# A change to a kernel

A Trainium2 kernel in Tile. Each change is traced through the code before it is run; then its result is given, and at the end why.

## The reference

~~~python
import numpy as np
import jax
import jax.numpy as jnp
def _softmax(x, axis=-1):
    return jax.nn.softmax(x, axis=axis)
def _gelu(x):
    return jax.nn.gelu(x, approximate=True)
def _silu(x):
    return jax.nn.silu(x)
def _sigmoid(x):
    return jax.nn.sigmoid(x)
def _layernorm(x, axis=-1, eps=1e-05):
    m = jnp.mean(x, axis=axis, keepdims=True)
    v = jnp.var(x, axis=axis, keepdims=True)
    return (x - m) / jnp.sqrt(v + eps)
def _scatter_add(tgt, idx, src, axis=0):
    return tgt.at[idx].add(src)
def _segment_sum(src, seg, n):
    return jax.ops.segment_sum(src, seg, n)
kernel_name = 'mk_recurrent_d1_jaxref_r4_e15d0d'
def setup_inputs(seed: int=0):
    np.random.seed(seed)
    _w = jnp.asarray
    def _L0_attn_setup():
        import jax, jax.numpy as jnp
        import numpy as np
        import math
        N_EMBD = 256
        N_HEAD = 16
        HEAD_DIM = N_EMBD // N_HEAD
        BLOCK_SIZE = 512
        ROPE_BASE = 10000.0
        B, T = (4, 512)
        def _rope_cache(n_pos):
            theta = 1.0 / ROPE_BASE ** (jnp.arange(0, HEAD_DIM, 2, dtype=jnp.float32) / HEAD_DIM)
            idx_theta = jnp.arange(n_pos, dtype=jnp.float32)[:, None] * theta[None, :]
            return (jnp.cos(idx_theta), jnp.sin(idx_theta))
        def _apply_rope(x):
            cos, sin = _rope_cache(x.shape[1])
            cos = cos[None, :, None, :]
            sin = sin[None, :, None, :]
            xs = x.reshape(*x.shape[:-1], HEAD_DIM // 2, 2)
            x0, x1 = (xs[..., 0], xs[..., 1])
            out = jnp.stack([x0 * cos - x1 * sin, x1 * cos + x0 * sin], axis=-1)
            return out.reshape(x.shape)
        key = jax.random.key(seed)
        ks = jax.random.split(key, 5)
        x = jax.random.normal(ks[0], (B, T, N_EMBD), dtype=jnp.float32)
        s1 = 1.0 / math.sqrt(N_EMBD)
        W_attn = jax.random.uniform(ks[1], (N_EMBD, 3 * N_EMBD), jnp.float32, -s1, s1)
        b_attn = jax.random.uniform(ks[2], (3 * N_EMBD,), jnp.float32, -s1, s1)
        W_proj = jax.random.uniform(ks[3], (N_EMBD, N_EMBD), jnp.float32, -s1, s1)
        b_proj = jax.random.uniform(ks[4], (N_EMBD,), jnp.float32, -s1, s1)
        return {'x': x, 'W_attn': W_attn, 'b_attn': b_attn, 'W_proj': W_proj, 'b_proj': b_proj}
    _L0_attn_in = _L0_attn_setup()
    def _L0_ffn_setup():
        import jax, jax.numpy as jnp
        import numpy as np
        DIM = 256
        HIDDEN = 768
        SCALE = 1.0 / 127.0
        def _dequant(w_int, dtype):
            return w_int.astype(dtype) * jnp.asarray(SCALE, dtype)
        key = jax.random.key(seed)
        k_x, k_g, k_u, k_d = jax.random.split(key, 4)
        x = jax.random.normal(k_x, (4, 512, DIM), dtype=jnp.float32)
        w_gate = jax.random.randint(k_g, (HIDDEN, DIM), -127, 128, dtype=jnp.int32)
        w_up = jax.random.randint(k_u, (HIDDEN, DIM), -127, 128, dtype=jnp.int32)
        w_down = jax.random.randint(k_d, (DIM, HIDDEN), -127, 128, dtype=jnp.int32)
        return {'x': x, 'w_gate': w_gate, 'w_up': w_up, 'w_down': w_down}
    _L0_ffn_in = _L0_ffn_setup()
    _d = {'L0_attn_x': _L0_attn_in['x'], 'L0_attn_W_attn': _L0_attn_in['W_attn'], 'L0_attn_b_attn': _L0_attn_in['b_attn'], 'L0_attn_W_proj': _L0_attn_in['W_proj'], 'L0_attn_b_proj': _L0_attn_in['b_proj'], 'L0_ffn_w_gate': _L0_ffn_in['w_gate'], 'L0_ffn_w_up': _L0_ffn_in['w_up'], 'L0_ffn_w_down': _L0_ffn_in['w_down']}
    _x0 = _d['L0_attn_x']
    _d['L0_attn_x'] = jax.random.normal(jax.random.fold_in(jax.random.key(seed), 1), (8, 1024, 256), dtype=_x0.dtype)
    del _x0
    return _d
def reference(L0_attn_x, L0_attn_W_attn, L0_attn_b_attn, L0_attn_W_proj, L0_attn_b_proj, L0_ffn_w_gate, L0_ffn_w_up, L0_ffn_w_down):
    def _L0_attn_ref(x, W_attn, b_attn, W_proj, b_proj):
        import jax, jax.numpy as jnp
        import numpy as np
        import math
        N_EMBD = 256
        N_HEAD = 16
        HEAD_DIM = N_EMBD // N_HEAD
        BLOCK_SIZE = 512
        ROPE_BASE = 10000.0
        B, T = (4, 512)
        def _rope_cache(n_pos):
            theta = 1.0 / ROPE_BASE ** (jnp.arange(0, HEAD_DIM, 2, dtype=jnp.float32) / HEAD_DIM)
            idx_theta = jnp.arange(n_pos, dtype=jnp.float32)[:, None] * theta[None, :]
            return (jnp.cos(idx_theta), jnp.sin(idx_theta))
        def _apply_rope(x):
            cos, sin = _rope_cache(x.shape[1])
            cos = cos[None, :, None, :]
            sin = sin[None, :, None, :]
            xs = x.reshape(*x.shape[:-1], HEAD_DIM // 2, 2)
            x0, x1 = (xs[..., 0], xs[..., 1])
            out = jnp.stack([x0 * cos - x1 * sin, x1 * cos + x0 * sin], axis=-1)
            return out.reshape(x.shape)
        Bx, Tx, C = x.shape
        qkv = jnp.einsum('btc,cd->btd', x, W_attn) + b_attn
        q, k, v = jnp.split(qkv, 3, axis=2)
        q = q.reshape(Bx, Tx, N_HEAD, HEAD_DIM).transpose(0, 2, 1, 3)
        k = k.reshape(Bx, Tx, N_HEAD, HEAD_DIM).transpose(0, 2, 1, 3)
        v = v.reshape(Bx, Tx, N_HEAD, HEAD_DIM).transpose(0, 2, 1, 3)
        q = _apply_rope(q)
        k = _apply_rope(k)
        scale = 1.0 / math.sqrt(HEAD_DIM)
        att = jnp.einsum('bhqd,bhkd->bhqk', q, k) * scale
        causal = jnp.tril(jnp.ones((Tx, Tx), dtype=bool))
        att = jnp.where(causal[None, None], att, -jnp.inf)
        att = jax.nn.softmax(att, axis=-1)
        y = jnp.einsum('bhqk,bhkd->bhqd', att, v)
        y = y.transpose(0, 2, 1, 3).reshape(Bx, Tx, C)
        return jnp.einsum('btc,cd->btd', y, W_proj) + b_proj
    def _L0_ffn_ref(x, w_gate, w_up, w_down):
        import jax, jax.numpy as jnp
        import numpy as np
        DIM = 256
        HIDDEN = 768
        SCALE = 1.0 / 127.0
        def _dequant(w_int, dtype):
            return w_int.astype(dtype) * jnp.asarray(SCALE, dtype)
        wg = _dequant(w_gate, x.dtype)
        wu = _dequant(w_up, x.dtype)
        wd = _dequant(w_down, x.dtype)
        gate = jnp.einsum('bsd,hd->bsh', x, wg)
        up = jnp.einsum('bsd,hd->bsh', x, wu)
        h = jax.nn.silu(gate) * up
        return jnp.einsum('bsh,dh->bsd', h, wd)
    x = L0_attn_x
    xn = _layernorm(x, axis=-1)
    s = _L0_attn_ref(xn, L0_attn_W_attn, L0_attn_b_attn, L0_attn_W_proj, L0_attn_b_proj)
    g = _silu(_L0_ffn_ref(xn, L0_ffn_w_gate, L0_ffn_w_up, L0_ffn_w_down))
    x = x + s * g
    return x
_drawn_inputs = setup_inputs
def setup_inputs(seed=0):
    import zlib
    import numpy as np
    out = dict(_drawn_inputs(seed))
    spreads = {}
    factors = {}
    for name, (base, spread) in spreads.items():
        noise = np.random.default_rng([zlib.crc32(name.encode()), seed]).standard_normal(out[name].shape)
        drawn = base * np.exp(spread * noise) if base else spread * noise
        out[name] = jnp.asarray(drawn.astype(out[name].dtype))
    for name, factor in factors.items():
        out[name] = (out[name] * factor).astype(out[name].dtype)
    return out
~~~

## The kernel

This version passes the check below. Lines that stand in the diff are not repeated here, as marked.

~~~python
from contextlib import ExitStack
import concourse.bass as bass
import concourse.tile as tile
from concourse import mybir
from concourse.bass import ts
from concourse.masks import make_identity
from concourse._compat import with_exitstack
F32 = mybir.dt.float32
F32R = mybir.dt.float32r
BF16 = mybir.dt.bfloat16
I32 = mybir.dt.int32
AF = mybir.ActivationFunctionType
ALU = mybir.AluOpType
AX = mybir.AxisListType
P = 128
HEADS = 16
HD = 16
SLOT = 32
VS = HD + 1
GROUPS = HEADS // 4
HALF = 512
PARTS = 4 * HD
ROWS = PARTS + 2
QSCALE = 1.0 / 127.0
LN_EPS = 1e-5
ROPE_BASE = 10000.0
MASKED = -1e30
@with_exitstack
def gated_block_kernel(ctx: ExitStack, tc: tile.TileContext, x, wqk, wv, bv, wp, bp, wg, wu, wd, rope, out):
    nc = tc.nc
    NB, S, C = x.shape
    NT = S // P
    CC = C // P
    HID = wg.shape[1]
    HC = HID // P
    QK = wqk.shape[1]
    QT = HALF // P
    ctx.enter_context(tc.manual_schedule())
    const = ctx.enter_context(tc.tile_pool(name="const", bufs=1))
    xpool = ctx.enter_context(tc.tile_pool(name="xpool", bufs=1))
# ... lines 41 to 64 stand in the diff
    bqk_sb = const.tile([P, QK // P], F32, name="bqk_sb")
    wv_sb = const.tile([P, CC, C], F32, name="wv_sb")
    bv_sb = const.tile([P, C], F32, name="bv_sb")
    wp_sb = const.tile([P, CC, C], F32, name="wp_sb")
    bp_sb = const.tile([P, C], F32, name="bp_sb")
# ... lines 70 to 82 stand in the diff
        cs = sp.tile([P, 2, QK // 2], F32, name="cs")
        nc.sync.dma_start(out=raw, in_=wqk.rearrange("(c p) n -> p c n", p=P))
        nc.scalar.dma_start(out=cs, in_=rope.partition_broadcast(P))
        nc.scalar.dma_start(out=wv_sb, in_=wv.rearrange("(c p) n -> p c n", p=P))
        nc.scalar.dma_start(out=bv_sb, in_=bv.partition_broadcast(P))
        ints = []
        for w, w_sb, name in ((wg, wg_sb, "wgi"), (wu, wu_sb, "wui"), (wd, wd_sb, "wdi")):
            wi = sp.tile([P, *w_sb.shape[1:]], I32, name=name)
            nc.sync.dma_start(out=wi, in_=w.rearrange("(c p) n -> p c n", p=P))
            ints.append((w_sb, wi))
        nc.scalar.dma_start(out=wp_sb, in_=wp.rearrange("(c p) n -> p c n", p=P))
        nc.scalar.dma_start(out=bp_sb, in_=bp.partition_broadcast(P))
        brow = sp.tile([P, QK], F32, name="brow")
        for c in range(CC + 1):
            src = raw[:, c, :].rearrange("p (n two) -> p n two", two=2)
            dst = (wqk_sb[:, c, :] if c < CC else brow).rearrange("p (n two) -> p n two", two=2)
            t0 = sp.tile([P, QK // 2], F32, tag="t0", name=f"t0_{c}")
            t1 = sp.tile([P, QK // 2], F32, tag="t1", name=f"t1_{c}")
            nc.vector.tensor_tensor(dst[:, :, 0], src[:, :, 0], cs[:, 0, :], ALU.mult)
            nc.vector.tensor_tensor(t0, src[:, :, 1], cs[:, 1, :], ALU.mult)
            nc.vector.tensor_tensor(dst[:, :, 0], dst[:, :, 0], t0, ALU.subtract)
# ... lines 104 to 239 stand in the diff
        def weights(self, half, kb, pair):
            lo = max(0, kb * P - half * HALF)
            pw = ps_tile(f"pw_{self.name}_{half}_{kb}_{pair}")
            for i in range(2):
# ... lines 244 to 251 stand in the diff
            e = pe.tile([P, 2, HALF], F32, tag="e", name=f"e_{self.name}_{half}_{kb}_{pair}")
            nc.scalar.activation(e[:, :, lo:], pw[:, :, lo:], AF.Exp)
            if kb * P >= half * HALF:
                nc.gpsimd.affine_select(
                    out=e[:, :, lo : lo + P],
                    in_=e[:, :, lo : lo + P],
                    pattern=[[0, 2], [1, P]],
                    compare_op=ALU.is_ge,
                    fill=0.0,
                    base=0,
# ... lines 262 to 268 stand in the diff
                self.av = ps_av.tile([P, HALF], F32, tag="av", name=f"av_{self.name}_{half}")
            for j in range(4):
# ... lines 271 to 277 stand in the diff
                )
# ... lines 279 to 411 stand in the diff
    import numpy as np
    import concourse.bacc as bacc
    from concourse.bass_utils import run_bass_kernel_spmd
    x = np.ascontiguousarray(L0_attn_x)
    W, bias = np.asarray(L0_attn_W_attn), np.asarray(L0_attn_b_attn)
    C = W.shape[0]
    wqk = np.zeros((C + P, 2 * C), np.float32)
    wqk[:C] = W[:, : 2 * C]
    wqk[C] = bias[: 2 * C]
    theta = np.float32(1.0) / np.float32(ROPE_BASE) ** (np.arange(0, HD, 2, dtype=np.float32) / np.float32(HD))
    angle = np.arange(HEADS, dtype=np.float32)[:, None] * theta[None, :]
    rope = np.zeros((2, 2, HEADS, HD // 2), np.float32)
    rope[0] = np.cos(angle)
    rope[1] = np.sin(angle)
    rope[:, 0] *= np.float32(HD**-0.5)
    arrays = {
        "x": x,
        "wqk": wqk,
        "wv": np.ascontiguousarray(W[:, 2 * C :]),
        "bv": np.ascontiguousarray(bias[2 * C :]),
        "wp": np.ascontiguousarray(L0_attn_W_proj),
        "bp": np.ascontiguousarray(L0_attn_b_proj),
        "wg": np.ascontiguousarray(np.asarray(L0_ffn_w_gate).T),
        "wu": np.ascontiguousarray(np.asarray(L0_ffn_w_up).T),
        "wd": np.ascontiguousarray(np.asarray(L0_ffn_w_down).T),
        "rope": rope.reshape(2, HEADS * HD),
    }
    nc = bacc.Bacc("TRN2", target_bir_lowering=False, num_devices=1, dynamic_dma_scratch_size=2048)
    args = [
        nc.dram_tensor(f"in_{name}", a.shape, mybir.dt.from_np(a.dtype), kind="ExternalInput").ap()
        for name, a in arrays.items()
    ]
    args.append(nc.dram_tensor("out_0", x.shape, F32, kind="ExternalOutput").ap())
    with tile.TileContext(nc) as tc:
        gated_block_kernel(tc, *args)
    r = run_bass_kernel_spmd(nc, [{f"in_{name}": a for name, a in arrays.items()}], core_ids=[0])
    return r.results[0]["out_0"]
~~~

## The check

Each version is built for the chip and then run in the instruction-level simulator with its race detector on. The run must end, and the outputs must be finite and agree with the reference within bounds. A version can fail by a data race, a semaphore race, a deadlock, NaN or inf, wrong values, a read of memory that it has not written, or a refusal by the build. The simulator fills memory that was never written with NaN and refuses most reads of bytes that still belong to an earlier tile. Tile gives a tile its slot at its first write; tiles of one tag take their slots in the order in which the code first writes them, while other ready work may be reordered; a deadlock over slots is found when the kernel is built.

## Change 1, to the kernel above

~~~diff
--- before.py
+++ after.py
@@ -41,24 +41,20 @@
     ps = ctx.enter_context(tc.tile_pool(name="ps", bufs=3, space=bass.MemoryType.PSUM))
     ps_av = ctx.enter_context(tc.tile_pool(name="ps_av", bufs=2, space=bass.MemoryType.PSUM))
     dram = ctx.enter_context(tc.tile_pool(name="dram", bufs=2, space=bass.MemoryType.DRAM))
-    def ps_tile(name):
-        return ps.tile([P, 2, HALF], F32, tag="ps", name=name)
-    def load_x(b):
-        t = xpool.tile([P, NT, C], F32, tag="x", name=f"x_{b}")
-        nc.sync.dma_start(out=t, in_=x[b].rearrange("(t p) d -> p t d", p=P))
-        return t
-    xs = {0: load_x(0)}
     ident = const.tile([P, P], F32, name="ident")
     make_identity(nc, ident)
-    ident_b = const.tile([P, P], BF16, name="ident_b")
-    make_identity(nc, ident_b)
-    mask_q = const.tile([P, P], BF16, name="mask_q")
+    mask_q = const.tile([P, S], BF16, name="mask_q")
     nc.gpsimd.memset(mask_q, 0.0)
     nc.gpsimd.affine_select(
-        out=mask_q, in_=mask_q, pattern=[[-1, P]], compare_op=ALU.is_ge, fill=MASKED, base=0, channel_multiplier=1
+        out=mask_q[:, S - P :],
+        in_=mask_q[:, S - P :],
+        pattern=[[-1, P]],
+        compare_op=ALU.is_ge,
+        fill=MASKED,
+        base=0,
+        channel_multiplier=1,
     )
-    eps = const.tile([P, 1], F32, name="eps")
-    nc.gpsimd.memset(eps, LN_EPS)
+    trash = const.tile([P, S], BF16, name="trash")
     one = const.tile([1, 1], F32, name="one")
     nc.gpsimd.memset(one, 1.0)
     wqk_sb = const.tile([P, CC, QK], F32, name="wqk_sb")
@@ -70,13 +66,17 @@
     wg_sb = const.tile([P, CC, HID], F32, name="wg_sb")
     wu_sb = const.tile([P, CC, HID], F32, name="wu_sb")
     wd_sb = const.tile([P, HC, C], F32, name="wd_sb")
-    v_sb = const.tile([P, NT, HEADS * VS + SLOT - VS], F32, name="v_sb")
-    nc.gpsimd.memset(v_sb, 1.0)
+    vs = []
+    for i in range(2):
+        v = const.tile([P, NT, HEADS * VS + SLOT - VS], F32, name=f"v_sb_{i}")
+        nc.gpsimd.memset(v, 1.0)
+        vs.append(v)
     stacks = []
     for i in range(2):
-        q_st = const.tile([ROWS, 4, S], F32R, name=f"q_st_{i}")
-        k_st = const.tile([ROWS, 4, S], F32R, name=f"k_st_{i}")
-        nc.gpsimd.memset(k_st[PARTS:, :, :].bitcast(F32), 1.0)
+        q_st = [const.tile([ROWS, 4, HALF], F32R, name=f"q_st_{i}_{half}") for half in range(2)]
+        k_st = [const.tile([ROWS, 4, HALF], F32R, name=f"k_st_{i}_{half}") for half in range(2)]
+        for t in k_st:
+            nc.gpsimd.memset(t[PARTS:, :, :].bitcast(F32), 1.0)
         stacks.append((q_st, k_st))
     with tc.tile_pool(name="setup", bufs=1) as sp:
         raw = sp.tile([P, CC + 1, QK], F32, name="raw")
@@ -104,136 +104,288 @@
             nc.gpsimd.tensor_tensor(dst[:, :, 1], src[:, :, 1], cs[:, 0, :], ALU.mult)
             nc.gpsimd.tensor_tensor(t1, src[:, :, 0], cs[:, 1, :], ALU.mult)
             nc.gpsimd.tensor_tensor(dst[:, :, 1], dst[:, :, 1], t1, ALU.add)
-        pb = ps_tile("pb")
+        pb = ps.tile([P, 2, HALF], F32, tag="ps", name="pb")
         for i in range(QK // P):
             nc.tensor.matmul(pb[:, 0, i : i + 1], brow[0:1, ts(i, P)], one, start=True, stop=True)
         nc.vector.tensor_copy(bqk_sb, pb[:, 0, : QK // P])
         for w_sb, wi in ints:
             nc.vector.tensor_copy(w_sb, wi)
+        for t in (wp_sb, bp_sb):
+            nc.vector.tensor_scalar(t, t, QSCALE / 2, None, ALU.mult)
     p1 = ctx.enter_context(tc.tile_pool(name="p1", bufs=1))
     p2 = ctx.enter_context(tc.tile_pool(name="p2", bufs=2))
-    p3 = ctx.enter_context(tc.tile_pool(name="p3", bufs=3))
     pe = ctx.enter_context(tc.tile_pool(name="pe", bufs=6))
-    def layer_norm(b):
-        xt = xs[b]
-        mv = p2.tile([P, NT, 2], F32, tag="mv", name=f"mv_{b}")
-        for t in range(NT):
+    later = []
+    allocated = [0]
+    def flush(age=0):
+        while later and allocated[0] - later[0][0] >= age:
+            later.pop(0)[1]()
+    def ps_tile(name):
+        flush(2)
+        allocated[0] += 1
+        return ps.tile([P, 2, HALF], F32, tag="ps", name=name)
+    def defer(work):
+        later.append((allocated[0], work))
+    def load_x(b):
+        t = xpool.tile([P, NT, C], F32, tag="x", name=f"x_{b}")
+        nc.sync.dma_start(out=t, in_=x[b].rearrange("(t p) d -> p t d", p=P))
+        xs[b] = t
+    def norm_steps(b):
+        stats = {}
+        def one(t):
+            if t == 0:
+                stats["mv"] = p2.tile([P, NT, 2], F32, tag="mv", name=f"mv_{b}")
             st = p2.tile([P, 6], F32, tag="st", name=f"st_{b}_{t}")
-            nc.vector.bn_stats(out=st, in_=xt[:, t, :])
-            nc.vector.bn_aggr(out=mv[:, t, :], in_=st)
-        rstd = p2.tile([P, NT], F32, tag="rstd", name=f"rstd_{b}")
-        nc.scalar.activation(rstd, mv[:, :, 1], AF.Sqrt, bias=eps)
-        nc.vector.reciprocal(rstd, rstd)
-        for t in range(NT):
-            nc.vector.tensor_scalar(
-                xt[:, t, :], xt[:, t, :], mv[:, t, 0:1], rstd[:, t : t + 1], ALU.subtract, ALU.mult
-            )
-    def project_in(b):
-        xn = xs[b]
-        xnT = p1.tile([P, CC, S], F32, tag="xnT", name=f"xnT_{b}")
-        for c in range(CC):
-            pt = ps_tile(f"pxt_{b}_{c}")
+            nc.vector.bn_stats(out=st, in_=xs[b][:, t, :])
+            nc.vector.bn_aggr(out=stats["mv"][:, t, :], in_=st)
+        def root():
+            var = p2.tile([P, NT], F32, tag="var", name=f"var_{b}")
+            rstd = p2.tile([P, NT], F32, tag="rstd", name=f"rstd_{b}")
+            t = p2.tile([P, NT], F32, tag="newton", name=f"newton_{b}")
+            nc.vector.tensor_scalar(var, stats["mv"][:, :, 1], LN_EPS, None, ALU.add)
+            nc.scalar.activation(rstd, var, AF.Ln)
+            nc.scalar.activation(rstd, rstd, AF.Exp, scale=-0.5)
+            nc.vector.tensor_tensor(t, rstd, rstd, ALU.mult)
+            nc.vector.scalar_tensor_tensor(t, t, -0.5, var, ALU.mult, ALU.mult)
+            nc.vector.scalar_tensor_tensor(rstd, t, 1.5, rstd, ALU.add, ALU.mult)
+            for i in range(NT):
+                nc.gpsimd.tensor_scalar(
+                    xs[b][:, i, :],
+                    xs[b][:, i, :],
+                    stats["mv"][:, i, 0:1],
+                    rstd[:, i : i + 1],
+                    ALU.subtract,
+                    ALU.mult,
+                )
+        return [lambda t=t: one(t) for t in range(NT)] + [root]
+    QU = S // 4
+    PIECE = 4 * HALF / 2.4e3
+    class Batch:
+        def __init__(self, b):
+            self.b = b
+            self.hs = {}
+        def transposes(self, c):
+            if c == 0:
+                self.xnT = p2.tile([P, CC, S], F32, tag="xnT", name=f"xnT_{self.b}")
+            pt = ps_tile(f"pxt_{self.b}_{c}")
             for t in range(NT):
-                nc.tensor.transpose(pt[:, t // QT, ts(t % QT, P)], xn[:, t, ts(c, P)], ident)
-            nc.scalar.copy(xnT[:, c, :], pt.rearrange("p a n -> p (a n)"))
-        qk = dram.tile([2, 2, HEADS, HD, S], F32, tag="qk", name=f"qk_{b}")
-        for n in range(HEADS * HD // P):
-            for which in range(2):
-                i = which * (QK // 2 // P) + n
-                pt = ps_tile(f"pqk_{b}_{i}")
-                for c in range(CC):
-                    for h in range(2):
-                        nc.tensor.matmul(
-                            pt[:, h, :],
-                            wqk_sb[:, c, ts(i, P)],
-                            xnT[:, c, ts(h, HALF)],
-                            start=(c == 0),
-                            stop=(c == CC - 1),
-                        )
-                flat = pt.rearrange("p a n -> p (a n)")
-                high = p2.tile([P, S], F32R, tag="high", name=f"high_{b}_{i}")
-                low = p2.tile([P, S], F32R, tag="low", name=f"low_{b}_{i}")
-                nc.scalar.activation(high, flat, AF.Identity, bias=bqk_sb[:, i : i + 1])
+                nc.tensor.transpose(pt[:, t // QT, ts(t % QT, P)], xs[self.b][:, t, ts(c, P)], ident)
+            nc.scalar.copy(self.xnT[:, c, :], pt.rearrange("p a n -> p (a n)"))
+        def project_qk(self, n, which, half):
+            b = self.b
+            if (n, which, half) == (0, 0, 0):
+                self.qk = dram.tile([2, 2, HEADS, HD, S], F32, tag="qk", name=f"qk_{b}")
+            i = which * (QK // 2 // P) + n
+            pt = ps_tile(f"pqk_{b}_{i}_{half}")
+            for c in range(CC):
+                nc.tensor.matmul(
+                    pt[:, 0, :],
+                    wqk_sb[:, c, ts(i, P)],
+                    self.xnT[:, c, ts(half, HALF)],
+                    start=(c == 0),
+                    stop=(c == CC - 1),
+                )
+            high = p2.tile([P, HALF], F32R, tag="high", name=f"high_{b}_{i}_{half}")
+            nc.scalar.activation(high, pt[:, 0, :], AF.Identity, bias=bqk_sb[:, i : i + 1])
+            def rest():
+                low = p2.tile([P, HALF], F32R, tag="low", name=f"low_{b}_{i}_{half}")
                 nc.vector.scalar_tensor_tensor(
-                    low, flat, bqk_sb[:, i : i + 1], high.bitcast(F32), ALU.add, ALU.subtract
+                    low, pt[:, 0, :], bqk_sb[:, i : i + 1], high.bitcast(F32), ALU.add, ALU.subtract
                 )
                 for part, t in enumerate((high, low)):
                     nc.sync.dma_start(
-                        out=qk[which, part, ts(n, P // HD)].rearrange("h d s -> (h d) s"), in_=t.bitcast(F32)
+                        out=self.qk[which, part, ts(n, P // HD), :, ts(half, HALF)].rearrange("h d s -> (h d) s"),
+                        in_=t.bitcast(F32),
                     )
-        for t2 in range(NT // 2):
+            defer(rest)
+        def project_v(self, t2):
+            b = self.b
+            if t2 == 0:
+                self.v = vs[b % 2]
             pt = ps_tile(f"pv_{b}_{t2}")
             for i in range(2):
                 for c in range(CC):
                     nc.tensor.matmul(
                         pt[:, i, :C],
-                        xnT[:, c, ts(2 * t2 + i, P)],
+                        self.xnT[:, c, ts(2 * t2 + i, P)],
                         wv_sb[:, c, :],
                         start=(c == 0),
                         stop=(c == CC - 1),
                     )
-            nc.vector.tensor_tensor(
-                v_sb[:, ts(t2, 2), : HEADS * VS].rearrange("p t (h s) -> p t h s", s=VS)[:, :, :, :HD],
-                pt[:, :, :C].rearrange("p t (h d) -> p t h d", d=HD),
-                bv_sb.rearrange("p (h d) -> p h d", d=HD)[:, None, :, :].to_broadcast([P, 2, HEADS, HD]),
-                ALU.add,
+            defer(
+                lambda: nc.vector.tensor_tensor(
+                    self.v[:, ts(t2, 2), : HEADS * VS].rearrange("p t (h s) -> p t h s", s=VS)[:, :, :, :HD],
+                    pt[:, :, :C].rearrange("p t (h d) -> p t h d", d=HD),
+                    bv_sb.rearrange("p (h d) -> p h d", d=HD)[:, None, :, :].to_broadcast([P, 2, HEADS, HD]),
+                    ALU.add,
+                )
             )
-        return xnT, qk
+        def project_in(self):
+            pieces = [(0.9, lambda c=c: self.transposes(c)) for c in range(CC)]
+            for n in range(HEADS * HD // P):
+                for which in range(2):
+                    for half in range(2):
+                        pieces.append((2 * PIECE, lambda a=(n, which, half): self.project_qk(*a)))
+            pieces += [(2 * PIECE, lambda t2=t2: self.project_v(t2)) for t2 in range(NT // 2)]
+            return pieces
+        def hidden(self, quarter, hc):
+            b = self.b
+            pt = ps_tile(f"pf_{b}_{quarter}_{hc}")
+            for i, w in ((0, wg_sb), (1, wu_sb)):
+                for c in range(CC):
+                    nc.tensor.matmul(
+                        pt[:, i, :QU],
+                        w[:, c, ts(hc, P)],
+                        self.xnT[:, c, ts(quarter, QU)],
+                        start=(c == 0),
+                        stop=(c == CC - 1),
+                    )
+            th = p2.tile([P, QU], F32, tag="th", name=f"th_{b}_{quarter}_{hc}")
+            nc.scalar.activation(th, pt[:, 0, :QU], AF.Tanh, scale=QSCALE / 2)
+            def rest():
+                h = p1.tile([P, QU], F32, tag="h", name=f"h_{b}_{quarter}_{hc}", bufs=HC + 2)
+                nc.vector.scalar_tensor_tensor(th, th, 1.0, pt[:, 0, :QU], ALU.add, ALU.mult)
+                nc.vector.scalar_tensor_tensor(h, pt[:, 1, :QU], QSCALE * QSCALE / 2, th, ALU.mult, ALU.mult)
+                self.hs[quarter, hc] = h
+            defer(rest)
+        def down(self, t):
+            b = self.b
+            if t == 0:
+                self.gate = p1.tile([P, NT, C], F32, tag="gate", name=f"gate_{b}")
+            quarter, i = t // 2, t % 2
+            pt = ps_tile(f"pd_{b}_{t}")
+            for hc in range(HC):
+                nc.tensor.matmul(
+                    pt[:, 0, :C],
+                    self.hs[quarter, hc][:, ts(i, P)],
+                    wd_sb[:, hc, :],
+                    start=(hc == 0),
+                    stop=(hc == HC - 1),
+                )
+            th = p2.tile([P, C], F32, tag="th", name=f"tg_{b}_{t}")
+            nc.scalar.activation(th, pt[:, 0, :C], AF.Tanh, scale=QSCALE / 2)
+            defer(
+                lambda: nc.vector.scalar_tensor_tensor(
+                    self.gate[:, t, :], th, 1.0, pt[:, 0, :C], ALU.add, ALU.mult
+                )
+            )
+        def feed_forward(self):
+            pieces = []
+            downs = []
+            for quarter in range(4):
+                for hc in range(HC):
+                    pieces.append((2 * PIECE, lambda a=(quarter, hc): self.hidden(*a)))
+                    if hc == 1:
+                        pieces += downs
+                        downs = []
+                downs += [(3 * PIECE, lambda t=2 * quarter + i: self.down(t)) for i in range(2)]
+            return pieces + downs
+        def transpose_y(self, half):
+            b = self.b
+            py = ps_tile(f"pyt_{b}_{half}")
+            for c in range(CC):
+                for i in range(QT):
+                    nc.tensor.transpose(py[:, c, ts(i, P)], self.y[half][:, i, ts(c, P)], ident)
+            yT = p1.tile([P, CC, HALF], F32, tag="yT", name=f"yT_{b}_{half}", bufs=2)
+            nc.scalar.copy(yT, py)
+            self.yT[half] = yT
+            res = p2.tile([P, QT, C], F32, tag="res", name=f"res_{b}_{half}")
+            nc.sync.dma_start(out=res, in_=x[b, ts(half, HALF), :].rearrange("(t p) d -> p t d", p=P))
+            self.res[half] = res
+        def project_out(self, t2):
+            b = self.b
+            half, at = t2 // 2, 2 * (t2 % 2)
+            pt = ps_tile(f"po_{b}_{t2}")
+            for i in range(2):
+                for c in range(CC):
+                    nc.tensor.matmul(
+                        pt[:, i, :C],
+                        self.yT[half][:, c, ts(at + i, P)],
+                        wp_sb[:, c, :],
+                        start=(c == 0),
+                        stop=(c == CC - 1),
+                    )
+            def rest():
+                res = self.res[half]
+                o = p1.tile([P, 2, C], F32, tag="o", name=f"o_{b}_{t2}")
+                nc.vector.tensor_tensor(
+                    o, pt[:, :, :C], bp_sb[:, None, :].to_broadcast([P, 2, C]), ALU.add
+                )
+                nc.gpsimd.tensor_tensor(o, o, self.gate[:, ts(t2, 2), :], ALU.mult)
+                nc.gpsimd.tensor_tensor(res[:, at : at + 2, :], res[:, at : at + 2, :], o, ALU.add)
+            defer(rest)
+        def store(self, half):
+            nc.sync.dma_start(
+                out=out[self.b, ts(half, HALF), :].rearrange("(t p) d -> p t d", p=P), in_=self.res[half]
+            )
+        def project(self):
+            self.yT, self.res = {}, {}
+            pieces = [(0.9, lambda half=half: self.transpose_y(half)) for half in range(2)]
+            pieces += [(2 * PIECE, lambda t2=t2: self.project_out(t2)) for t2 in range(NT // 2)]
+            return pieces
     class Group:
-        def __init__(self, b, g, qk):
-            self.name = f"{b}_{g}"
-            self.g = g
-            self.q_st, self.k_st = stacks[(b * GROUPS + g) % 2]
-            heads = ts(g, 4)
-            nc.gpsimd.memset(self.q_st[PARTS:, :, :].bitcast(F32), 0.0)
+        def __init__(self, batch, g):
+            self.batch, self.g = batch, g
+            self.name = f"{batch.b}_{g}"
+            self.q_st, self.k_st = stacks[(batch.b * GROUPS + g) % 2]
+            self.top = p2.tile([P, NT, 4], F32, tag="top", name=f"top_{self.name}")
+            self.av = None
+        def load(self, which, half):
+            st = (self.q_st, self.k_st)[which][half]
             for part in range(2):
                 for copy in range(2):
-                    for st, which, block in ((self.q_st, 0, 2 * part + copy), (self.k_st, 1, 2 * copy + part)):
-                        nc.sync.dma_start(
-                            out=st[ts(block, HD), :, :].bitcast(F32),
-                            in_=qk[which, part, heads].rearrange("h d s -> d h s"),
-                        )
-            self.top = p2.tile([P, NT, 4], F32, tag="top", name=f"top_{self.name}")
-            self.av = None
+                    block = 2 * copy + part if which else 2 * part + copy
+                    nc.sync.dma_start(
+                        out=st[ts(block, HD), :, :].bitcast(F32),
+                        in_=self.batch.qk[which, part, ts(self.g, 4), :, ts(half, HALF)].rearrange("h d s -> d h s"),
+                    )
         def maxima_units(self):
             return [(qt, j) for qt in range(NT) for j in range(0, 4, 2 if qt < QT else 1)]
         def maxima(self, qt, j):
+            half, at = qt // QT, ts(qt % QT, P)
             n = (qt + 1) * P
             pm = ps_tile(f"pm_{self.name}_{qt}_{j}")
-            cols = n if qt < QT else n // 2
             for i in range(2):
-                head, at = (j + i, 0) if qt < QT else (j, i * cols)
-                diagonal = qt < QT or i == 1
+                head = j if half else j + i
+                cols = n - half * HALF if i == half or not half else HALF
                 nc.tensor.matmul(
                     pm[:, i, :cols],
-                    self.q_st[:, head, ts(qt, P)],
-                    self.k_st[:, head, at : at + cols],
+                    self.q_st[half][:PARTS, head, at],
+                    self.k_st[i if half else 0][:PARTS, head, :cols],
                     start=True,
-                    stop=not diagonal,
-                )
-                if diagonal:
-                    nc.tensor.matmul(pm[:, i, cols - P : cols], ident_b, mask_q, start=False, stop=True)
-            if qt < QT:
-                nc.vector.tensor_reduce(self.top[:, qt, j : j + 2], pm[:, :, :cols], AX.X, ALU.max, negate=True)
-            else:
-                nc.vector.tensor_reduce(self.top[:, qt, j : j + 1], pm[:, :, :cols], AX.XY, ALU.max, negate=True)
+                    stop=True,
+                )
+            for head, scores in (
+                [(j, pm.rearrange("p a n -> p (a n)")[:, :n])] if half else [(j + i, pm[:, i, :n]) for i in range(2)]
+            ):
+                nc.vector.tensor_tensor_reduce(
+                    trash[:, :n],
+                    scores,
+                    mask_q[:, S - n :],
+                    1.0,
+                    MASKED,
+                    ALU.add,
+                    ALU.max,
+                    self.top[:, qt, head : head + 1],
+                )
+            flush()
         def shift_queries(self, half):
             here = ts(half, QT)
             parts = p2.tile([P, QT, 2, 4], F32R, tag="parts", name=f"parts_{self.name}_{half}")
-            nc.vector.tensor_copy(parts[:, :, 0, :], self.top[:, here, :])
-            nc.vector.tensor_tensor(
-                parts[:, :, 1, :], self.top[:, here, :], parts[:, :, 0, :].bitcast(F32), ALU.subtract
+            nc.vector.tensor_scalar(parts[:, :, 0, :], self.top[:, here, :], -1.0, None, ALU.mult)
+            nc.vector.scalar_tensor_tensor(
+                parts[:, :, 1, :], self.top[:, here, :], -1.0, parts[:, :, 0, :].bitcast(F32), ALU.mult, ALU.subtract
             )
             pt = ps_av.tile([P, HALF], F32, tag="av", name=f"pq_{self.name}_{half}")
             for i in range(QT):
                 nc.tensor.transpose(
                     pt[:8, ts(i, P)], parts[:, i].rearrange("p r h -> p (r h)").bitcast(F32), ident
                 )
-            rows = p2.tile([8, HALF], F32, tag="rows", name=f"rows_{self.name}_{half}")
-            nc.vector.tensor_copy(rows, pt[:8, :])
+            rows = p1.tile([8, HALF], F32, tag="rows", name=f"rows_{self.name}_{half}")
+            nc.scalar.copy(rows, pt[:8, :])
             for r in range(2):
                 nc.sync.dma_start(
-                    out=self.q_st[PARTS + r : PARTS + r + 1, :, ts(half, HALF)].bitcast(F32), in_=rows[ts(r, 4), :]
+                    out=self.q_st[half][PARTS + r : PARTS + r + 1, :, :].bitcast(F32), in_=rows[ts(r, 4), :]
                 )
         def weight_steps(self):
             return [(half, kb) for half in range(2) for kb in range((half + 1) * QT)]
@@ -244,8 +396,8 @@
                 head = 2 * pair + i
                 nc.tensor.matmul(
                     pw[:, i, lo:],
-                    self.k_st[:, head, ts(kb, P)],
-                    self.q_st[:, head, half * HALF + lo : (half + 1) * HALF],
+                    self.k_st[kb // QT][:, head, ts(kb % QT, P)],
+                    self.q_st[half][:, head, lo:],
                     start=True,
                     stop=True,
                 )
@@ -262,7 +414,7 @@
                     channel_multiplier=-1,
                 )
             return e
-        def values(self, y, half, kb, es):
+        def values(self, half, kb, es):
             lo = max(0, kb * P - half * HALF)
             last = (half + 1) * QT - 1
             if kb == 0:
@@ -271,7 +423,7 @@
                 at = (4 * self.g + j) * VS
                 nc.tensor.matmul(
                     self.av[ts(j, SLOT), lo:],
-                    v_sb[:, kb, at : at + SLOT],
+                    self.batch.v[:, kb, at : at + SLOT],
                     es[j // 2][:, j % 2, lo:],
                     start=(kb == 0),
                     stop=(kb == last),
@@ -279,133 +431,142 @@
             if kb != last:
                 return None
             avs = p2.tile([P, HALF], F32, tag="avs", name=f"avs_{self.name}_{half}")
-            nc.vector.tensor_copy(avs, self.av)
-            return lambda: self.finish(y, half, avs)
-        def finish(self, y, half, avs):
+            nc.scalar.copy(avs, self.av)
+            return lambda: self.finish(half, avs)
+        def finish(self, half, avs):
+            if self.g == 0:
+                self.batch.y = getattr(self.batch, "y", {})
+                self.batch.y[half] = p2.tile([P, QT, C], F32, tag="y", name=f"y_{self.batch.b}_{half}")
             pt = ps_av.tile([P, QT, 4, SLOT], F32, tag="av", name=f"py_{self.name}_{half}")
             for i in range(QT):
                 nc.tensor.transpose(pt[:, i].rearrange("p h s -> p (h s)"), avs[:, ts(i, P)], ident)
             rec = p2.tile([P, QT, 4], F32, tag="rec", name=f"rec_{self.name}_{half}")
             nc.vector.reciprocal(rec, pt[:, :, :, HD])
             nc.vector.tensor_tensor(
-                y[:, ts(half, QT), ts(self.g, 4 * HD)].rearrange("p t (h d) -> p t h d", d=HD),
+                self.batch.y[half][:, :, ts(self.g, 4 * HD)].rearrange("p t (h d) -> p t h d", d=HD),
                 pt[:, :, :, :HD],
                 rec[:, :, :, None].to_broadcast([P, QT, 4, HD]),
                 ALU.mult,
             )
-    MAXIMA = (0, 0, 2, 2, 3, 3, 3, 3, 3, 3, 2, 0)
-    def attention(b, group, qk):
-        y = p1.tile([P, NT, C], F32, tag="y", name=f"y_{b}")
-        waiting, endings = [], []
-        def add_values(count):
-            for _ in range(count):
-                of, half, kb, es = waiting.pop(0)
-                ending = of.values(y, half, kb, es)
-                if ending:
-                    endings.append(ending)
+    STEPS = 3 * QT
+    MAXIMA = (3, 3, 2, 1, 1, 2, 2, 2, 2, 2, 2, 2)
+    waiting, endings = [], []
+    def add_values(count):
+        for _ in range(count):
+            of, half, kb, es = waiting.pop(0)
+            ending = of.values(half, kb, es)
+            if ending:
+                endings.append(ending)
+    def attention(groups, at, fill, vector):
+        group = groups[at]
+        after = groups[at + 1] if at + 1 < len(groups) else None
+        loaded = groups[at + 2] if at + 2 < len(groups) else None
+        units = after.maxima_units() if after else []
+        for n, (half, kb) in enumerate(group.weight_steps()):
+            now = units[: MAXIMA[n]]
+            units = units[MAXIMA[n] :]
+            if n == 5 and after:
+                after.shift_queries(0)
+            es = [group.weights(half, kb, 0)]
+            if now:
+                after.maxima(*now.pop(0))
+            es.append(group.weights(half, kb, 1))
+            fill(n)
+            while now:
+                after.maxima(*now.pop(0))
+            flush()
+            if n == 1:
+                group.shift_queries(1)
+            if endings:
+                endings.pop(0)()
+            waiting.append((group, half, kb, es))
+            if len(waiting) == 3:
+                add_values(2)
+            if vector:
+                vector.pop(0)()
+            if loaded:
+                if n == QT - 1:
+                    loaded.load(0, 0)
+                elif n == 2 * QT - 1:
+                    loaded.load(1, 0)
+                elif n == STEPS - 1:
+                    loaded.load(0, 1)
+                    loaded.load(1, 1)
+    def run(pieces):
+        for _, piece in pieces:
+            piece()
+    xs = {}
+    batches = [Batch(b) for b in range(NB)]
+    groups = [None] * (NB * GROUPS)
+    def open_group(i):
+        if i < len(groups):
+            groups[i] = Group(batches[i // GROUPS], i % GROUPS)
+    load_x(0)
+    for work in norm_steps(0):
+        work()
+    run(batches[0].project_in())
+    flush()
+    load_x(1)
+    for i in range(2):
+        open_group(i)
+        for half in range(2):
+            for which in range(2):
+                groups[i].load(which, half)
+    rest = batches[0].feed_forward()
+    run(rest[:8])
+    rest = rest[8:]
+    units = groups[0].maxima_units()
+    for n, unit in enumerate(units):
+        groups[0].maxima(*unit)
+        if n % 4 == 3:
+            run(rest[:1])
+            rest = rest[1:]
+        if n == 12:
+            groups[0].shift_queries(0)
+    flush()
+    vector = norm_steps(1)
+    for work in vector:
+        work()
+    stored = []
+    for b in range(NB):
+        fillers = []
+        if b:
+            fillers += batches[b - 1].project()
+        if b + 1 < NB:
+            fillers += batches[b + 1].project_in()
+        fillers += rest if b == 0 else batches[b].feed_forward()
+        rate = sum(us for us, _ in fillers) / (GROUPS * STEPS)
+        spent = [0.0, 0]
+        done = b - 1
+        x_at = (6 if b else 0) + CC
+        def fill(n, fillers=fillers, rate=rate, spent=spent, b=b, x_at=x_at):
+            allowed = (spent[1] + 1) * rate
+            spent[1] += 1
+            while fillers and spent[0] + fillers[0][0] / 2 <= allowed:
+                us, piece = fillers.pop(0)
+                spent[0] += us
+                piece()
+            if spent[1] == STEPS and b:
+                for half in range(2):
+                    batches[b - 1].store(half)
+            if spent[1] == STEPS + 1 and b + 2 < NB:
+                load_x(b + 2)
+                vectors.extend([lambda: None] * STEPS + norm_steps(b + 2))
+        vectors = []
         for g in range(GROUPS):
-            after, units = None, []
-            for n, (half, kb) in enumerate(group.weight_steps()):
-                if n == 1:
-                    group.shift_queries(1)
-                now = units[: MAXIMA[n]]
-                units = units[MAXIMA[n] :]
-                es = [group.weights(half, kb, 0)]
-                for unit in now[:1]:
-                    after.maxima(*unit)
-                es.append(group.weights(half, kb, 1))
-                for unit in now[1:]:
-                    after.maxima(*unit)
-                if endings:
-                    endings.pop(0)()
-                if n == 0 and g + 1 < GROUPS:
-                    after = Group(b, g + 1, qk)
-                    units = after.maxima_units()
-                if n == 8 and after is not None:
-                    after.shift_queries(0)
-                waiting.append((group, half, kb, es))
-                if len(waiting) == 3:
-                    add_values(2)
-            group = after
-        while waiting:
-            add_values(1)
-        while endings:
-            endings.pop(0)()
-        return y
-    def feed_forward(b, xnT, group):
-        gate = p1.tile([P, NT, C], F32, tag="gate", name=f"gate_{b}")
-        units = group.maxima_units()
-        QU = S // 4
-        for quarter in range(4):
-            hs = []
-            for hc in range(HC):
-                pt = ps_tile(f"pf_{b}_{quarter}_{hc}")
-                for i, w in ((0, wg_sb), (1, wu_sb)):
-                    for c in range(CC):
-                        nc.tensor.matmul(
-                            pt[:, i, :QU],
-                            w[:, c, ts(hc, P)],
-                            xnT[:, c, ts(quarter, QU)],
-                            start=(c == 0),
-                            stop=(c == CC - 1),
-                        )
-                sg = p2.tile([P, QU], F32, tag="sg", name=f"sg_{b}_{quarter}_{hc}")
-                nc.scalar.activation(sg, pt[:, 0, :QU], AF.Silu, scale=QSCALE)
-                h = p1.tile([P, QU], F32, tag="h", name=f"h_{b}_{quarter}_{hc}", bufs=HC + 2)
-                nc.vector.scalar_tensor_tensor(h, pt[:, 1, :QU], QSCALE, sg, ALU.mult, ALU.mult)
-                hs.append(h)
-                if quarter:
-                    group.maxima(*units.pop(0))
-            for i in range(QU // P):
-                t = quarter * (QU // P) + i
-                pt = ps_tile(f"pd_{b}_{t}")
-                for hc in range(HC):
-                    nc.tensor.matmul(
-                        pt[:, 0, :C], hs[hc][:, ts(i, P)], wd_sb[:, hc, :], start=(hc == 0), stop=(hc == HC - 1)
-                    )
-                nc.scalar.activation(gate[:, t, :], pt[:, 0, :C], AF.Silu, scale=QSCALE)
-                if quarter:
-                    group.maxima(*units.pop(0))
-            if quarter == 2:
-                group.shift_queries(0)
-        return gate
-    def project_out(b, y, gate):
-        for half in range(2):
-            rows = x[b, ts(half, HALF), :].rearrange("(t p) d -> p t d", p=P)
-            res = p2.tile([P, QT, C], F32, tag="res", name=f"res_{b}_{half}")
-            nc.sync.dma_start(out=res, in_=rows)
-            py = ps_tile(f"pyt_{b}_{half}")
-            for c in range(CC):
-                for i in range(QT):
-                    nc.tensor.transpose(py[:, c, ts(i, P)], y[:, half * QT + i, ts(c, P)], ident)
-            yT = p2.tile([P, CC, HALF], F32, tag="yT", name=f"yT_{b}_{half}")
-            nc.scalar.copy(yT, py)
-            for i in range(QT):
-                t = half * QT + i
-                pt = ps_tile(f"po_{b}_{t}")
-                for c in range(CC):
-                    nc.tensor.matmul(
-                        pt[:, 0, :C], yT[:, c, ts(i, P)], wp_sb[:, c, :], start=(c == 0), stop=(c == CC - 1)
-                    )
-                o = p3.tile([P, C], F32, tag="o", name=f"o_{b}_{t}")
-                nc.vector.tensor_tensor(o, pt[:, 0, :C], bp_sb, ALU.add)
-                nc.gpsimd.tensor_tensor(o, o, gate[:, t, :], ALU.mult)
-                nc.gpsimd.tensor_tensor(res[:, i, :], res[:, i, :], o, ALU.add)
-            nc.sync.dma_start(out=out[b, ts(half, HALF), :].rearrange("(t p) d -> p t d", p=P), in_=res)
-    layer_norm(0)
-    done = None
-    for b in range(NB):
-        xnT, qk = project_in(b)
-        group = Group(b, 0, qk)
-        if done is not None:
-            project_out(*done)
-        if b + 1 < NB:
-            xs[b + 1] = load_x(b + 1)
-        gate = feed_forward(b, xnT, group)
-        if b + 1 < NB:
-            layer_norm(b + 1)
-        done = b, attention(b, group, qk), gate
-    project_out(*done)
+            i = b * GROUPS + g
+            open_group(i + 2)
+            attention(groups, i, fill, vectors)
+            groups[i] = None
+        run(fillers)
+    while waiting:
+        add_values(1)
+    while endings:
+        endings.pop(0)()
+    run(batches[-1].project())
+    flush()
+    for half in range(2):
+        batches[-1].store(half)
 def kernel(
     L0_attn_x, L0_attn_W_attn, L0_attn_b_attn, L0_attn_W_proj, L0_attn_b_proj, L0_ffn_w_gate, L0_ffn_w_up, L0_ffn_w_down
 ):
~~~

### Trace

1. Hunks in order.
 - Setup: `ident_b` and `eps` go; `mask_q` becomes [P, 1024] BF16; `trash` is new.
 - `v_sb` becomes two buffers in `vs`. Each stack splits into two halves of 512, and the memset of the q rows goes.
 - `wp_sb` and `bp_sb` are scaled by `QSCALE / 2`.
 - `flush`/`defer` postpone PSUM readers. The norm uses Ln/Exp plus a Newton step, and silu becomes tanh.
 - `Batch` holds pieces: transposes, projections, feed-forward, `project`.
 - `maxima` uses `tensor_tensor_reduce` with the mask.
 - `values`/`finish` write `batch.y[half]`, tag `y`, two slots.
 - `attention` takes fillers. The main loop paces them by `rate`, and `waiting`/`endings` now cross batches.

2. Space, in bytes per partition.
 - Const and x: x 8192, ident 512, mask and trash 4096, wqk 4096, wv/bv/wp/bp 6144, wg/wu/wd 18432, vs 2·9184 = 18368, stacks 8·8192 = 65536, small 64. Sum 125440.
 - p2: xnT 16384, high 4096, low 4096, th 2048, avs 4096, y 8192, res 8192, small about 1024. Sum 48128.
 - p1: h 8192, gate 8192, yT 8192, o 2048, rows 2048. Sum 28672.
 - pe: 24576.
 - Total 226816. 224 KiB less the 2048 of `dynamic_dma_scratch_size=2048` is about 222 KiB, so it fits by a few hundred bytes. PSUM: 3·2 + 2 = 8 banks, exactly full.

3. Algebra. silu(z) = z/2·(1 + tanh(z/2)) with z = QSCALE·p. `hidden` gives (th+1)·pg·pu·QSCALE²/2, which is right. `gate` lacks QSCALE/2, and `wp_sb`/`bp_sb` carry it. The norm is (var+eps)^-0.5, and the Newton step is t = -0.5·r²·var, r·(t+1.5): correct. The negation of `top` moved into `shift_queries`.

4. Mask. For query tile qt, n = (qt+1)·128, and `mask_q[:, S - n :]` ends on the triangular block, so the diagonal lines up. For half 1, i=0 has cols 512 and i=1 has n−512, contiguous in the flattened `pm`. One PSUM and one SBUF input are read, and the write to `trash` goes to SBUF. The Trainium skill allows one PSUM tensor input on VectorE.

5. PSUM ring. Tile k is stamped k. `flush(2)` runs its reader at the start of allocation k+3, before its slot is needed. Three slots suffice.
 Do `high` and `th`, with two slots, suffice? The write of `high` k+2 comes before the deferred read of `high` k in code. The write is on ScalarE and the reads are on VectorE and, for `high`, also in the `nc.sync` store, and those reads need only earlier results, so no cycle appears between the engine queues. Whether a manual schedule refuses such an inversion is not shown; some risk remains. `h` has 8 slots: six of one quarter and two of the next before the downs, which is enough.

6. Stacks. Group i+2 reuses group i's stacks. `load(0, 0)` comes at n=3, after the last half-0 weights (n=0..3). `load(1, 0)` comes at n=7, after kb 0..3 of half 1. The rest comes at n=11. The maxima counts sum to 24, with 8 by n=2, and `shift_queries(0)` comes at n=5. Rows 64 and 65 of q are written before the weights read them, and maxima reads only `[:PARTS]`. Nothing is missing.

7. x. `load_x(b + 2)` comes at filler step 13. By then about 25 us of pieces are spent at the batch-1 rate, and `transposes` of b+1 end by 10.4, so the single slot is safe. The norm steps use 21 pops from there, inside the batch. `qk` of b+1 is complete before group 2's n=3: 28 steps at 1.21 (b=0) is 33.9 against 22.3.

8. y across batches. Who writes `y[1]` of batch 0 in columns 192:256? `finish` of group 3, half 1, which follows `values` for kb=7. Count `waiting`: each step appends one, and at length 3 two are removed. The lengths are 1, 2, 1, 2, 1, ..., so an even step count leaves 2. After batch 0, 4·12 = 48 steps, the list holds (g3, half 1, kb 6) and (g3, half 1, kb 7). The lines that drain `waiting` stand after the whole b loop, so nothing empties it between batches.

9. Batch 1, first step. `fillers += batches[b - 1].project()` puts `transpose_y(0)` and `transpose_y(1)` first, at 0.9 each. PIECE = 2048/2400 = 0.853. The sum is 8.63 + 22.28 + 61.44 = 92.35, so rate = 92.35/48 = 1.924.
 - `fill(0)`: allowed = 1.924. Piece 1: 0 + 0.45 ≤ 1.924, so it runs and spent = 0.9.
 - Piece 2: 0.9 + 0.45 = 1.35 ≤ 1.924, so `transpose_y(1)` runs too.
 - Piece 3: 1.8 + 0.853 = 2.65 > 1.924, so it stops.
 Only after `fill(n)` does this step append and call `add_values(2)`, which issues kb 6 and, on the next removal, kb 7. With three entries, those two are removed and the ending is queued. `endings.pop(0)()` runs `finish` at n=1.

10. Does any line close it? `flush()` handles only `later`, not `endings`. Dependencies follow code order, so a read traced before its write is not delayed for it; the later write waits for the read instead. `transpose_y(1)` reads `self.y[half][:, i, ts(c, P)]` with c=1, columns 128:256, for i = 0..3. Columns 192:256 of `y_0_1` have no earlier writer: group 3 alone covers `ts(3, 64)`, and `y_0_1` is the first tile in its slot. The bytes are unwritten, or left from the closed setup pool. `y_0_0` is complete, since its finish ran during group 3.

11. Other batches. Batches 2 to 7 start with the same parity (96, 144, ... steps) and repeat the early read, over stale bytes of an older y. The last batch drains before `project()`, so it is ordered properly.

12. Weighing. The early read at batch 1, n=0 is fixed by the trace order and arises on every schedule. It touches a quarter of the columns of `y_0_1` before they are written. A NaN downstream would be a consequence of it. The two-slot inversion of step 5 is only a possible refusal at build. The forecast is a read of memory never written.

Verdict before the run: it reads memory that it has not written, or goes out of bounds (chance of passing: 5 in 100).

### Result

The version produced NaN or inf.

~~~text
NonfiniteError: pyt_0_1_2430 has 32768 nan elements, 25%
~~~

## Trying a fix

Step 10 found this fault. Columns 192:256 of `y_0_1` fill 64 partitions by 512 columns of `pyt_0_1`: 32768 of 131072 elements, the reported 25%. `transpose_y(1)` must be traced after step n=1 runs `finish`; reordering `project` achieves that and keeps values flowing across batches.

~~~diff
--- before.py
+++ after.py
@@ -321,6 +321,8 @@
         def project(self):
             self.yT, self.res = {}, {}
-            pieces = [(0.9, lambda half=half: self.transpose_y(half)) for half in range(2)]
-            pieces += [(2 * PIECE, lambda t2=t2: self.project_out(t2)) for t2 in range(NT // 2)]
+            pieces = []
+            for half in range(2):
+                pieces.append((0.9, lambda half=half: self.transpose_y(half)))
+                pieces += [(2 * PIECE, lambda t2=t2: self.project_out(t2)) for t2 in (2 * half, 2 * half + 1)]
             return pieces
     class Group:
~~~

At rate 1.924, two output projections bring `spent` to 4.31. `transpose_y(1)` then needs 4.76, above 3.848 at n=1 and below 5.772 at n=2, so `finish` precedes it. Batch 7's rate of 1.46 delays it further. The total cost, the tiles and the later pacing stay the same. A numerical or race fault hidden behind the NaN is the remaining risk, and it looks small. Chance of passing: 84 in 100.

The patched version passed the check.

The run confirms that moving `transpose_y(1)` behind two output projections removes the NaN, and no second fault appeared; the patched version was not run on a chip. The patch cures the fault: each tile is now read after its writers are traced. It keeps the carried pipeline and all fillers. The order rests on pacing, with no explicit tie between `finish` and `transpose_y`, so other piece costs could bring the fault back.

## Why change 1 failed

The deciding rule is Tile's, as step 10 uses it: accesses are ordered as the code traces them, so a read traced before its write is not delayed for it. Before the change, `attention` emptied `waiting` and `endings` before it returned `y`, and `project_out` came later, so every column had its writer first. A chip would be harmed too: it would transpose whatever bytes lay there and give wrong values (not run).

The trace in hindsight. Steps 8 to 10 decided it: two entries left in `waiting`, both transposes admitted by 1.35 ≤ 1.924, and `ts(3, 64)` unwritten. Step 12 named unwritten memory and NaN as its consequence.

The result fits the first of step 10's alternatives, unwritten bytes. Step 5's doubt about `high` was about a refusal by the build. The failing version built, and the patched version keeps those lines and passes, so it is no second fault. Step 11's later batches are covered by the same reordering.

To carry over. When work is moved into a paced filler queue while a pipeline's tail is carried across the loop boundary, count what is still queued when each filler piece runs, and check that all writers of the bytes it reads are traced before it.
